# A change to a kernel

A Trainium2 kernel in Tile. Each change is traced through the code before it is run; then its result is given, and at the end why.

## The inputs

From the reference program:

~~~python
kernel_name = 'mk_hybrid_d1_jaxref_r8_485be2'
~~~

The reference program's inputs, by name, type and shape:

~~~text
L0_attn_a_x: float32 [16, 256, 128]
L0_attn_a_w_qkv: float32 [128, 384]
L0_attn_a_w_out: float32 [128, 128]
L0_attn_a_head_scales: float32 [8]
L0_attn_b_Wq: float32 [128, 128]
L0_attn_b_Wk: float32 [128, 128]
L0_attn_b_Wv: float32 [128, 128]
L0_ffn_Wr: float32 [8, 128]
L0_ffn_br: float32 [8]
L0_ffn_W1: float32 [8, 512, 128]
L0_ffn_b1: float32 [8, 512]
L0_ffn_W2: float32 [8, 128, 512]
L0_ffn_b2: float32 [8, 128]
L0_ffn_gamma: float32 [128]
L0_ffn_beta: float32 [128]
~~~

## The kernel

This version passes the check below. Parts that the changes do not touch are left out, as marked.

~~~python
import math
from contextlib import ExitStack
import concourse.bass as bass
import concourse.tile as tile
from concourse import mybir
from concourse.masks import make_causal_mask, make_identity
from concourse._compat import with_exitstack
F32 = mybir.dt.float32
I32 = mybir.dt.int32
AF = mybir.ActivationFunctionType
ALU = mybir.AluOpType
AX = mybir.AxisListType
ENG = mybir.EngineType
PSUM = bass.MemoryType.PSUM
DRAM = bass.MemoryType.DRAM
P = 128
T = 256
NT = T // P
C = 128
HA, DA = 8, 16
# ... lines 21 to 27 stand in the diff
EPS = 1e-5
NEG = -1e30
LAG = {"a": 7, "b": 11}
def tiles_of(ct):
    return 2 * ct + E - 1
# ... lines 33 to 36 left out
C_LT = C_G + E
C_I = C_LT + E * E
C_N = C_I + NEM
@with_exitstack
def block_kernel(
    ctx: ExitStack,
    tc: tile.TileContext,
    x: bass.AP,
    wqT_a: bass.AP,
    wk_a: bass.AP,
    wv_a: bass.AP,
    wo_a: bass.AP,
    hs: bass.AP,
    wq_b: bass.AP,
    wk_b: bass.AP,
    wv_b: bass.AP,
    wr: bass.AP,
    br: bass.AP,
    we: bass.AP,
    gamma: bass.AP,
    beta: bass.AP,
    cst: bass.AP,
    out: bass.AP,
):
    nc = tc.nc
    NBE = x.shape[0] // T
    assert sum(CHUNKS) == NBE
    const = ctx.enter_context(tc.tile_pool(name="const", bufs=1))
    work = ctx.enter_context(tc.tile_pool(name="work", bufs=2))
# ... lines 66 to 73 stand in the diff
        before, open_ = pool_last
        if group is None or (open_ and open_[0][1] != group):
            before = [j for j, _ in open_] or before
            open_ = []
        for j in before:
            tc.add_manual_dep(i.ins, j.name, NOSYNC, reason="order of the source")
        if group is None:
            pool_last[:] = [[i.ins], []]
        else:
            pool_last[:] = [before, open_ + [(i.ins, group)]]
        return i
    xb = [const.tile([P, NT, C], F32, name=f"x{b}") for b in range(NBE)]
    def load_x(b):
        nc.sync.dma_start(
            out=xb[b], in_=x[b * T:(b + 1) * T, :].rearrange("(t p) c -> p t c", p=P)
        )
    def loaded(name, ap, eng=nc.sync):
        t = const.tile(list(ap.shape), F32, name=name)
# ... lines 92 to 97 left out
    wqk_a = const.tile([P, 2, C], F32, name="wqk_a")
# ... lines 99 to 110 left out
    os = [dpool.tile([tiles_of(NT * n) * P, C], F32, name=f"os{i}") for i, n in enumerate(CHUNKS)]
# ... lines 112 to 118 left out
    for b in range(8, NBE):
        load_x(b)
    gamma_sb = const.tile([P, C], F32, name="gamma_sb")
    nc.sync.dma_start(out=gamma_sb, in_=gamma.partition_broadcast(P))
    beta_sb = const.tile([P, C], F32, name="beta_sb")
    nc.sync.dma_start(out=beta_sb, in_=beta.partition_broadcast(P))
    wq_b_sb = loaded("wq_b_sb", wq_b)
    wqk_b = const.tile([P, 2, C], F32, name="wqk_b")
    nc.sync.dma_start(out=wqk_b[:, 1, :], in_=wk_b)
    wv_b_sb = loaded("wv_b_sb", wv_b)
    ident = const.tile([P, P], F32, name="ident")
    make_identity(nc, ident)
    cmask = const.tile([P, P], F32, name="cmask")
    make_causal_mask(nc, cmask, NEG)
    ones = const.tile([P, P], F32, name="ones")
    nc.gpsimd.memset(ones, 1.0)
    mhalf = const.tile([P, NT], F32, name="mhalf")
    nc.gpsimd.memset(mhalf, -0.5)
    mfold = const.tile([P, C], F32, name="mfold")
    nc.vector.scalar_tensor_tensor(
        out=mfold, in0=cst_sb[:, C_DD:C_DD + C], scalar=hs_sb[:, 0:1],
        in1=cst_sb[:, C_ID:C_ID + C], op0=ALU.mult, op1=ALU.add,
    )
    wq_ps = ps_mm.tile([P, C], F32, tag="mm", name="wq_ps")
    nc.tensor.matmul(wq_ps, lhsT=wqT_a_sb, rhs=mfold, start=True, stop=True)
# ... lines 144 to 169 stand in the diff
                ALU.subtract, ALU.mult,
            )
    def transposed(src, n):
        ps = ps_mm.tile([P, T], F32, tag="mm", name=f"tp_{n}")
        for t in range(NT):
            nc.tensor.transpose(ps[:, t * P:(t + 1) * P], src[:, t, :], ident)
        dst = work.tile([P, T], F32, tag="xT2", name=f"xT2_{n}", bufs=3)
        nc.scalar.copy(dst, ps)
        return dst
    class Unit:
        def __init__(self, kind, b):
            self.kind, self.b, self.n = kind, b, f"{kind}{b}"
            self.causal = kind == "a"
            self.nh, self.d = (HA, DA) if self.causal else (HB, DB)
            self.nq = self.nh // 4
# ... lines 185 to 204 stand in the diff
            wqk = wqk_a if self.causal else wqk_b
            ps = ps_mm.tile([P, 2, T], F32, tag="mm", name=f"pj_{self.n}")
            for w in range(2):
                nc.tensor.matmul(
                    ps[:, w, :], lhsT=wqk[:, w, :], rhs=self.xnT, start=True, stop=True
# ... lines 210 to 223 stand in the diff
                nc.tensor.matmul(
                    ps[:, t, :], lhsT=self.xnT[:, t * P:(t + 1) * P], rhs=wv,
                    start=True, stop=True,
                )
# ... lines 228 to 230 left out
            )
        def scores(self, k):
            quad, pair = divmod(k, 2)
            if k == 0:
# ... lines 235 to 241 stand in the diff
            for t, col, nk in blocks:
                def part(t=t, col=col, nk=nk):
                    for j in range(2):
                        r = 32 * (2 * pair + j)
                        nc.tensor.matmul(
                            ps[:, j, col:col + nk],
                            lhsT=qT[r:r + self.d, t * P:(t + 1) * P],
                            rhs=kT[r:r + self.d, 0:nk],
                            start=True, stop=True,
                        )
                parts.append(part)
            def after():
                heads = slice(2 * k, 2 * k + 2)
                if self.causal:
                    dg = ps.rearrange("p j (a k) -> p j a k", k=P)[:, :, 0:3:2, :]
                    nc.vector.tensor_tensor(
                        dg, dg,
                        cmask.unsqueeze(1).unsqueeze(1).to_broadcast([P, 2, 2, P]), ALU.add,
                    )
                    for t, col, nk in blocks:
                        nc.vector.tensor_reduce(
                            self.m[:, t, heads], ps[:, :, col:col + nk],
                            axis=AX.X, op=ALU.max, negate=True,
                        )
                else:
                    nc.vector.tensor_reduce(
                        self.m[:, :, heads].rearrange("p t j -> p j t"),
                        ps.rearrange("p j (t k) -> p j t k", k=T),
                        axis=AX.X, op=ALU.max, negate=True,
                    )
            return parts, after
        def shift(self):
            ps = ps_mm.tile([self.nh, T], F32, tag="mm", name=f"mt_{self.n}")
            for t in range(NT):
# ... lines 276 to 289 stand in the diff
            parts = []
            for t, col, q0 in blocks:
                def part(t=t, col=col, q0=q0):
                    for j in range(2):
                        r = 32 * (2 * pair + j)
                        nc.tensor.matmul(
                            ps[:, j, col:col + T - q0],
                            lhsT=kT[r:r + d1, t * P:(t + 1) * P],
                            rhs=qT[r:r + d1, q0:T],
                            start=True, stop=True,
                        )
                parts.append(part)
            def after():
                w = 2 * T - P if self.causal else 2 * T
                pT = work.tile([P, 2, 512], F32, tag="pT", name=f"pT_{self.n}_{k}", bufs=6)
                nc.scalar.activation(pT[:, :, 0:w], ps[:, :, 0:w], AF.Exp)
                if self.causal:
                    dg = pT.rearrange("p j (a k) -> p j a k", k=P)[:, :, 0:3:2, :]
                    pooled(nc.gpsimd.affine_select(
# ... lines 309 to 313 left out
        def weighted(self, qp):
            ps = ps_mm.tile([P, 2, T], F32, tag="mm", name=f"av_{self.n}_{qp}")
            for i in range(2):
                quad = 2 * qp + i
                for t in range(NT):
                    q0 = P if self.causal and t == 1 else 0
                    for j in range(4):
                        nc.tensor.matmul(
                            ps[32 * j:32 * j + 32, i, q0:T],
                            lhsT=self.va[:, t, quad * 4 + j, :],
                            rhs=self.pT[2 * quad + j // 2]
                            [:, j % 2, t * T:t * T + T - q0],
                            start=(t == 0), stop=(t == 1),
                        )
            av = work.tile([P, 2, T], F32, tag="avs", name=f"avs_{self.n}_{qp}", bufs=4)
            nc.scalar.copy(av, ps)
            self.avs[qp] = av
        def end_a(self):
            d = DA
            ps = ps_mm.tile([P, 2, 2, P], F32, tag="mm", name=f"ot_{self.n}")
# ... lines 334 to 341 left out
            on = work.tile([P, 2, C], F32, tag="on", name=f"on_{self.n}")
# ... lines 343 to 348 left out
            pt = ps_mm.tile([P, T], F32, tag="mm", name=f"onp_{self.n}")
# ... lines 350 to 355 left out
            py = ps_mm.tile([P, 2, C], F32, tag="mm", name=f"y_{self.n}")
# ... lines 357 to 362 left out
        def end_b(self, t):
            d = DB
            if t == 0:
                self.on = work.tile([P, 2, C], F32, tag="on", name=f"on_{self.n}")
            ps = ps_mm.tile([P, 4, P], F32, tag="mm", name=f"ot_{self.n}_{t}")
            for quad in range(4):
                nc.tensor.transpose(
                    ps[:, quad, :], self.avs[quad // 2][:, quad % 2, t * P:(t + 1) * P], ident
                )
            pv = ps.rearrange("p q (j s) -> p (q j) s", s=32)
            rec = small.tile([P, HB], F32, tag="rec", name=f"rec_{self.n}_{t}")
            nc.vector.reciprocal(rec, pv[:, :, d])
            nc.vector.tensor_tensor(
                self.on[:, t, :].rearrange("p (h d) -> p h d", d=d), pv[:, :, 0:d],
                rec.unsqueeze(2).to_broadcast([P, HB, d]), ALU.mult,
            )
            if t == 1:
                pooled(nc.gpsimd.tensor_tensor(xb[self.b], self.on, xb[self.b], ALU.add))
    class Chunk:
        def __init__(self, layer, c):
            self.layer, self.c, self.n = layer, c, f"{layer}{c}"
            self.b0 = sum(CHUNKS[:c])
            self.nb = CHUNKS[c]
            self.ct = NT * self.nb
            self.ne = tiles_of(self.ct)
            self.nbt = (self.ne + TB - 1) // TB
            self.xs, self.os = xs[c], os[c]
            self.tgt, self.tgtT = {}, {}
# ... lines 391 to 399 stand in the diff
            if self.lg is None:
                self.lg = small.tile(
                    [P, self.ct, E], F32, tag="rl", name=f"rl_{self.n}", bufs=2
                )
            tT = self.tgtT.pop(b)
            ps = ps_mm.tile([P, NT, E], F32, tag="mm", name=f"lg_{self.n}_{b}")
            for t in range(NT):
                nc.tensor.matmul(
                    ps[:, t, :], lhsT=tT[:, t * P:(t + 1) * P], rhs=wr_sb,
                    start=True, stop=True,
                )
            t0 = (b - self.b0) * NT
            nc.vector.tensor_tensor(
# ... lines 413 to 419 stand in the diff
            def best(lg, i):
                m = small.tile([P, CT], F32, tag=f"rm{i}", name=f"rm{i}_{self.n}", bufs=1)
                nc.vector.tensor_reduce(m, lg, axis=AX.X, op=ALU.max)
                eq = small.tile(shape, F32, tag="req", name=f"req{i}_{self.n}", bufs=2)
                nc.vector.tensor_tensor(
                    eq, lg, m.unsqueeze(2).to_broadcast(shape), ALU.is_equal
                )
                nc.vector.tensor_tensor(eq, eq, desc, ALU.mult)
                k = small.tile([P, CT], F32, tag="rk", name=f"rk{i}_{self.n}", bufs=2)
                nc.vector.tensor_reduce(k, eq, axis=AX.X, op=ALU.max)
                one = small.tile(shape, F32, tag=f"one{i}", name=f"one{i}_{self.n}", bufs=2)
                nc.vector.tensor_tensor(
# ... lines 432 to 449 stand in the diff
            nc.vector.tensor_scalar(wa, ex, 1.0, None, ALU.add)
            nc.vector.reciprocal(wa, wa)
            nc.vector.tensor_tensor(self.w[:, 1, :], ex, wa, ALU.mult)
        def count(self):
            n = self.ct * E
            ps = ps_mm.tile([n, P], F32, tag="mm", name=f"dt_{self.n}")
# ... lines 456 to 458 left out
            tot = small.tile([n, P], F32, tag="dtot", name=f"dtot_{self.n}", bufs=1)
            nc.vector.tensor_copy(tot, ps)
            self.tot = tot
        def ranks(self):
            n, tot = self.ct * E, self.tot
            ps = ps_mm.tile([P, n + E], F32, tag="mm", name=f"dr_{self.n}")
# ... lines 465 to 471 left out
            nc.tensor.matmul(
                ps[:, n:n + E], lhsT=tot, rhs=cst_sb[0:n, C_G:C_G + E], start=True, stop=True
            )
            rk = small.tile([P, n + E], F32, tag="drk", name=f"drk_{self.n}", bufs=1)
            nc.vector.tensor_copy(rk, ps)
# ... lines 477 to 483 stand in the diff
            nc.vector.tensor_tensor(
                cmp, rk[:, k8:k8 + E].unsqueeze(2).to_broadcast(shape),
                cst_sb[:, C_I:C_I + CT].unsqueeze(1).to_broadcast(shape), ALU.is_gt,
            )
            nt = small.tile([P, E], F32, tag="dn", name=f"dn_{n}", bufs=1)
            nc.vector.tensor_reduce(nt, cmp, axis=AX.X, op=ALU.add)
            shape = [P, E, E]
            lt = small.tile(shape, F32, tag="dl", name=f"dl_{n}", bufs=1)
            nc.vector.tensor_tensor(
                lt, nt.unsqueeze(1).to_broadcast(shape),
                cst_sb[:, C_LT:C_LT + E * E].rearrange("p (a b) -> p a b", b=E), ALU.mult,
            )
            off = small.tile([P, E], F32, tag="do", name=f"do_{n}", bufs=1)
            nc.vector.tensor_reduce(off, lt, axis=AX.X, op=ALU.add)
            shape = [P, CT, E]
            at = small.tile(shape, F32, tag="dA", name=f"dA_{n}", bufs=1)
            nc.vector.tensor_tensor(
# ... lines 501 to 514 stand in the diff
            )
            shape = [P, ne, E]
            cmp = small.tile(shape, F32, tag="dp", name=f"dp_{n}", bufs=1)
            nc.vector.tensor_tensor(
                cmp, cst_sb[:, C_I:C_I + ne].unsqueeze(2).to_broadcast(shape),
                end.unsqueeze(1).to_broadcast(shape), ALU.is_ge,
            )
            te = small.tile([P, ne], F32, tag="dq", name=f"dq_{n}", bufs=1)
            nc.vector.tensor_reduce(te, cmp, axis=AX.X, op=ALU.add)
            ti = small.tile([P, ne], I32, tag="dti", name=f"dti_{n}", bufs=2)
            nc.vector.tensor_scalar(ti, te, float(E - 1), None, ALU.min)
            self.ti = ti
        def scatter(self, t, k):
            i = nc.gpsimd.indirect_dma_start(
                out=self.xs, out_offset=bass.IndirectOffsetOnAxis(
                    ap=self.idx[:, k, t:t + 1], axis=0),
                in_=self.tgt[t // NT][:, t % NT, :], in_offset=None,
                bounds_check=self.ne * P - 1, oob_is_err=False,
            )
            g = f"sc_{self.n}"
# ... lines 535 to 554 stand in the diff
                in_=self.xs[b * TB * P:(b * TB + k) * P, :].rearrange("(j p) c -> p j c", p=P),
            )
            self.s[f"x{b}"] = x4
        def turn_rows(self, b):
            k = min(TB, self.ne - b * TB)
            x4 = self.s.pop(f"x{b}")
            ps = ps_mm.tile([P, TB * P], F32, tag="mm", name=f"xt_{self.n}_{b}")
            for j in range(k):
                nc.tensor.transpose(ps[:, j * P:(j + 1) * P], x4[:, j, :], ident)
            xT = work.tile([P, TB * P], F32, tag="xT", name=f"xT_{self.n}_{b}")
            nc.vector.tensor_copy(xT[:, 0:k * P], ps[:, 0:k * P])
            self.s[f"xT{b}"] = xT
# ... lines 567 to 573 stand in the diff
                    ps[:, f, :], lhsT=w[:, f * P:(f + 1) * P],
                    rhs=self.s[f"xT{b}"][:, j * P:(j + 1) * P], start=True, stop=True,
                )
            for f in range(NF):
                bias = w[:, W_B1 + f:W_B1 + f + 1]
                if f == NF - 1:
                    nc.vector.tensor_scalar(hT[:, f, :], ps[:, f, :], bias, 0.0, ALU.add, ALU.max)
# ... lines 581 to 583 left out
        def down(self, i):
            b, j = divmod(i, TB)
            w, hT = self.s.pop(f"w{i}"), self.s.pop(f"h{i}")
            ps = ps_mm.tile([P, C], F32, tag="mm", name=f"o_{self.n}_{i}")
            for f in range(NF):
                nc.tensor.matmul(
                    ps, lhsT=hT[:, f, :], rhs=w[:, W_2 + f * C:W_2 + (f + 1) * C],
# ... lines 591 to 611 stand in the diff
                b, j = divmod(i, TB)
# ... lines 613 to 717 stand in the diff
        for k in range(u.pairs):
            s_at[slot + k] = (u, k)
# ... lines 720 to 774 stand in the diff
                if ps:
                    ps[t]()
                if pt:
                    pt[t]()
            if fs:
# ... lines 780 to 797 stand in the diff
        dtype=np.float32,
    ) / np.sqrt(3.0, dtype=np.float32)
    c = np.zeros((P, C_N), np.float32)
# ... lines 801 to 805 left out
    c[:, C_DESC:C_DESC + E] = np.arange(E, 0, -1, dtype=np.float32)
    i = np.arange(P)
    c[:, C_U:C_U + P] = i[:, None] < i
    same = i[:, None] % E == i % E
    c[:, C_L:C_L + P] = same & (i[:, None] // E < i // E)
    c[:, C_G:C_G + E] = i[:, None] % E == i[:E]
    c[:, C_LT:C_LT + E * E] = (P * (i[:E, None] > i[:E])).reshape(-1)
    c[:, C_I:C_I + NEM] = P * np.arange(NEM)
    return c
def kernel(**inputs):
# ... lines 816 to 838 left out
        ], axis=2),
# ... lines 840 to 845 left out
    args = [
        nc.dram_tensor(k, v.shape, mybir.dt.from_np(v.dtype), kind="ExternalInput").ap()
        for k, v in arrays.items()
    ]
    args.append(nc.dram_tensor("out_dram", (x.size // C, C), F32, kind="ExternalOutput").ap())
# ... lines 851 to 854 left out
~~~

## The check

Each version is built for the chip and then run in the instruction-level simulator with its race detector on. The run must end, and the outputs must be finite and agree with the reference within bounds. A version can fail by a data race, a semaphore race, a deadlock, NaN or inf, wrong values, a read of memory that it has not written, or a refusal by the build. The simulator fills memory that was never written with NaN and refuses most reads of bytes that still belong to an earlier tile. Tile gives a tile its slot at its first write; tiles of one tag take their slots in the order in which the code first writes them, while other ready work may be reordered; a deadlock over slots is found when the kernel is built.

## Change 1, to the kernel above

~~~diff
--- before.py
+++ after.py
@@ -21,7 +21,7 @@
 HB, DB = 16, 8
 E, F = 8, 512
 NF = F // P
-CHUNKS = (3, 5, 5, 3)
+CHUNKS = (3, 4, 6, 3)
 CTM = NT * max(CHUNKS)
 TB = 4
 W_2, W_B2, W_B1, W_N = F, 2 * F, 2 * F + C, 2 * F + C + NF
@@ -66,8 +66,8 @@
     small = ctx.enter_context(tc.tile_pool(name="small", bufs=4))
     dpool = ctx.enter_context(tc.tile_pool(name="dram", bufs=1, space=DRAM))
     ps_att = ctx.enter_context(tc.tile_pool(name="ps_att", bufs=2, space=PSUM))
-    ps_h = ctx.enter_context(tc.tile_pool(name="ps_h", bufs=2, space=PSUM))
-    ps_mm = ctx.enter_context(tc.tile_pool(name="ps_mm", bufs=2, space=PSUM))
+    ps_mm = ctx.enter_context(tc.tile_pool(name="ps_mm", bufs=4, space=PSUM))
+    ctx.enter_context(tc.manual_schedule(engines={ENG.PE, ENG.DVE, ENG.Activation, ENG.SP}))
     NOSYNC = mybir.DependencyInfo(mybir.DependencyClass.NoSync, mybir.DependencyReason.DATA)
     pool_last = [[], []]
     def pooled(i, group=None):
@@ -144,26 +144,30 @@
     nc.vector.tensor_copy(wqk_a[:, 0, :], wq_ps)
     nc.vector.tensor_scalar(wqk_b[:, 0, :], wq_b_sb, 1.0 / math.sqrt(DB), None, ALU.mult)
     NQK = 3
-    qk_big = [const.tile([P, 2, HB // 4, T], F32, name=f"qk{i}") for i in range(NQK)]
+    qk_big = [const.tile([P, HB // 4, 2, T], F32, name=f"qk{i}") for i in range(NQK)]
     v_big = [const.tile([P, NT, HB, 32], F32, name=f"v{i}") for i in range(NQK)]
     def cleared(kind, i):
         d = DA if kind == "a" else DB
-        nc.vector.memset(qk_big[i][:, 1, :, :], 1.0)
+        nc.vector.memset(qk_big[i][:, :, 1, :], 1.0)
         pooled(nc.gpsimd.memset(v_big[i], 0.0))
         pooled(nc.gpsimd.memset(v_big[i][:, :, :, d:d + 1], 1.0))
     for i in range(NQK):
         cleared("a", i)
+    qk_mem = [dpool.tile([P, 2 * T], F32, name=f"qkm{i}") for i in range(3)]
     order_b = [(NQK - 1 + b) % NQK for b in range(NBE)]
-    def layernorm(src, dst, n):
-        st = small.tile([P, NT, 6], F32, tag="st", name=f"st_{n}")
-        mv = small.tile([P, NT, 2], F32, tag="mv", name=f"mv_{n}")
+    def statistics(src, n):
+        st = small.tile([P, NT, 6], F32, tag="st", name=f"st_{n}", bufs=6)
+        mv = small.tile([P, NT, 2], F32, tag="mv", name=f"mv_{n}", bufs=6)
         for t in range(NT):
             nc.vector.bn_stats(st[:, t, :], src[:, t, :])
         for t in range(NT):
             nc.vector.bn_aggr(mv[:, t, :], st[:, t, :])
-        r = small.tile([P, NT], F32, tag="lnr", name=f"lnr_{n}")
+        r = small.tile([P, NT], F32, tag="lnr", name=f"lnr_{n}", bufs=6)
         pooled(nc.gpsimd.tensor_scalar(r, mv[:, :, 1], EPS, None, ALU.add))
         pooled(nc.gpsimd.tensor_tensor(r, r, mhalf, ALU.pow))
+        return mv, r
+    def normed(src, dst, stats):
+        mv, r = stats
         for t in range(NT):
             nc.vector.tensor_scalar(
                 dst[:, t, :], src[:, t, :], mv[:, t, 0:1], r[:, t:t + 1],
@@ -185,20 +189,21 @@
             self.pairs = self.nh // 2
             if self.causal:
                 i, half = divmod(b % (2 * NQK), 2)
-                self.qk = qk_big[i][:, :, 2 * half:2 * half + 2, :]
+                self.qk = qk_big[i][:, 2 * half:2 * half + 2, :, :]
                 self.va = v_big[i][:, :, HA * half:HA * half + HA, :]
             else:
                 i = order_b[b]
                 self.qk, self.va = qk_big[i], v_big[i]
                 if b < NQK:
                     self.clear = i
+            self.mem = b % len(qk_mem)
             self.pT = {}
             self.avs = {}
         def norm(self):
-            if not self.causal and self.b < NQK:
-                cleared("b", self.clear)
+            self.st = statistics(xb[self.b], self.n)
+        def norm2(self):
             self.xn = work.tile([P, NT, C], F32, tag="xn", name=f"xn_{self.n}")
-            layernorm(xb[self.b], self.xn, self.n)
+            normed(xb[self.b], self.xn, self.st)
         def turn(self):
             self.xnT = transposed(self.xn, self.n)
         def project(self):
@@ -210,14 +215,24 @@
                 )
             sg = work.tile([P, 2, T], F32, tag="qks", name=f"qks_{self.n}")
             nc.scalar.copy(sg, ps)
-            d = self.d
-            for h in range(self.nh):
-                quad, j = divmod(h, 4)
-                nc.scalar.dma_start(
-                    out=self.qk[32 * j:32 * j + d, :, quad, :],
-                    in_=sg[h * d:(h + 1) * d, :, :],
+            self.sg = sg
+        def spread(self):
+            nc.sync.dma_start(
+                out=qk_mem[self.mem].rearrange("p (w t) -> p w t", w=2), in_=self.sg
+            )
+        def spread2(self):
+            d, nq = self.d, self.nq
+            src = qk_mem[self.mem].rearrange(
+                "(q j i) w -> j i q w", q=nq, j=4
+            )
+            for j in range(4):
+                nc.sync.dma_start(
+                    out=self.qk[32 * j:32 * j + d].rearrange("i q w t -> i q (w t)"),
+                    in_=src[j],
                 )
         def values(self):
+            if not self.causal and self.b < NQK:
+                cleared("b", self.clear)
             ps = ps_mm.tile([P, NT, C], F32, tag="mm", name=f"v_{self.n}")
             wv = wv_a_sb if self.causal else wv_b_sb
             for t in range(NT):
@@ -235,7 +250,7 @@
                 self.m = small.tile(
                     [P, NT, self.nh], F32, tag="m", name=f"m_{self.n}", bufs=3
                 )
-            qT, kT = self.qk[:, 0, quad, :], self.qk[:, 1, quad, :]
+            qT, kT = self.qk[:, quad, 0, :], self.qk[:, quad, 1, :]
             ps = ps_att.tile([P, 2, 512], F32, tag="att", name=f"s_{self.n}_{k}")
             blocks = ((0, 0, P), (1, P, T)) if self.causal else ((0, 0, T), (1, T, T))
             parts = []
@@ -276,14 +291,16 @@
                 nc.tensor.transpose(ps[:, t * P:(t + 1) * P], self.m[:, t, :], ident)
             ms = work.tile([self.nh, T], F32, tag="ms", name=f"ms_{self.n}")
             nc.scalar.copy(ms, ps)
+            self.ms = ms
+        def shift2(self):
             for quad in range(self.nq):
-                nc.scalar.dma_start(
-                    out=self.qk[self.d::32, 0, quad, :],
-                    in_=ms[4 * quad:4 * quad + 4, :],
+                nc.sync.dma_start(
+                    out=self.qk[self.d::32, quad, 0, :],
+                    in_=self.ms[4 * quad:4 * quad + 4, :],
                 )
         def weights(self, k):
             quad, pair = divmod(k, 2)
-            qT, kT = self.qk[:, 0, quad, :], self.qk[:, 1, quad, :]
+            qT, kT = self.qk[:, quad, 0, :], self.qk[:, quad, 1, :]
             d1 = self.d + 1
             ps = ps_att.tile([P, 2, 512], F32, tag="att", name=f"st_{self.n}_{k}")
             blocks = ((0, 0, 0), (1, T, P)) if self.causal else ((0, 0, 0), (1, T, 0))
@@ -391,9 +408,14 @@
             self.s = {}
             self.lg = None
         def norm(self, b):
+            self.s[f"st{b}"] = statistics(xb[b], f"{self.n}_{b}")
+        def norm2(self, b):
             t = work.tile([P, NT, C], F32, tag="tgt", name=f"tgt_{self.n}_{b}", bufs=12)
-            layernorm(xb[b], t, f"{self.n}_{b}")
+            normed(xb[b], t, self.s.pop(f"st{b}"))
             self.tgt[b - self.b0] = t
+            pooled(nc.gpsimd.tensor_tensor(
+                xb[b], xb[b], beta_sb.unsqueeze(1).to_broadcast([P, NT, C]), ALU.add
+            ))
         def turn(self, b):
             self.tgtT[b] = transposed(self.tgt[b - self.b0], f"{self.n}_{b}")
         def logits(self, b):
@@ -413,7 +435,7 @@
                 self.lg[:, t0:t0 + NT, :], ps,
                 br_sb.unsqueeze(1).to_broadcast([P, NT, E]), ALU.add,
             )
-        def route(self):
+        def route(self, which):
             CT = self.ct
             shape = [P, CT, E]
             desc = cst_sb[:, C_DESC:C_DESC + E].unsqueeze(1).to_broadcast(shape)
@@ -432,18 +454,23 @@
                     one, eq, k.unsqueeze(2).to_broadcast(shape), ALU.is_equal
                 )
                 return m, one
-            m1, one1 = best(self.lg, 0)
-            lg2 = small.tile(shape, F32, tag="rl2", name=f"rl2_{self.n}", bufs=1)
-            nc.vector.scalar_tensor_tensor(
-                out=lg2, in0=one1, scalar=NEG, in1=self.lg, op0=ALU.mult, op1=ALU.add
-            )
-            m2, one2 = best(lg2, 1)
-            self.one = (one1, one2)
+            if which == 0:
+                self.m1, self.one1 = best(self.lg, 0)
+                self.lg2 = small.tile(shape, F32, tag="rl2", name=f"rl2_{self.n}", bufs=1)
+                nc.vector.scalar_tensor_tensor(
+                    out=self.lg2, in0=self.one1, scalar=NEG, in1=self.lg,
+                    op0=ALU.mult, op1=ALU.add,
+                )
+                return
+            self.m2, self.one2 = best(self.lg2, 1)
+            self.one = (self.one1, self.one2)
             m = small.tile(shape, F32, tag="dm", name=f"dm_{self.n}", bufs=1)
-            nc.vector.tensor_tensor(m, one1, one2, ALU.add)
+            nc.vector.tensor_tensor(m, self.one1, self.one2, ALU.add)
             self.m = m
+        def gates(self):
+            CT = self.ct
             ex = small.tile([P, CT], F32, tag="rex", name=f"rex_{self.n}", bufs=1)
-            nc.vector.tensor_tensor(ex, m2, m1, ALU.subtract)
+            nc.vector.tensor_tensor(ex, self.m2, self.m1, ALU.subtract)
             nc.scalar.activation(ex, ex, AF.Exp)
             self.w = small.tile([P, 2, CT], F32, tag="rw", name=f"rw_{self.n}", bufs=3)
             wa = self.w[:, 0, :]
@@ -477,7 +504,6 @@
             self.rk = rk
         def slots(self):
             CT, n, rk = self.ct, self.n, self.rk
-            ne = self.ne
             k8 = CT * E
             shape = [P, E, CT]
             cmp = small.tile(shape, F32, tag="dc", name=f"dc_{n}", bufs=1)
@@ -501,14 +527,18 @@
                 at, rk[:, 0:k8].rearrange("p (t e) -> p t e", e=E),
                 off.unsqueeze(1).to_broadcast(shape), ALU.add,
             )
-            idx = small.tile([P, 2, CT], I32, tag="didx", name=f"didx_{n}", bufs=3)
-            for k in range(2):
-                sl = small.tile(shape, F32, tag="dsl", name=f"dsl_{n}{k}", bufs=2)
-                nc.vector.tensor_tensor(sl, at, self.one[k], ALU.mult)
-                sf = small.tile([P, CT], F32, tag="dsf", name=f"dsf_{n}{k}", bufs=2)
-                nc.vector.tensor_reduce(sf, sl, axis=AX.X, op=ALU.add)
-                nc.vector.tensor_copy(idx[:, k, :], sf)
-            self.idx = idx
+            self.idx = small.tile([P, 2, CT], I32, tag="didx", name=f"didx_{n}", bufs=3)
+            self.at, self.nt, self.off = at, nt, off
+            self.places(0)
+        def places(self, k):
+            CT, n = self.ct, self.n
+            sl = small.tile([P, CT, E], F32, tag="dsl", name=f"dsl_{n}{k}", bufs=2)
+            nc.vector.tensor_tensor(sl, self.at, self.one[k], ALU.mult)
+            sf = small.tile([P, CT], F32, tag="dsf", name=f"dsf_{n}{k}", bufs=2)
+            nc.vector.tensor_reduce(sf, sl, axis=AX.X, op=ALU.add)
+            nc.vector.tensor_copy(self.idx[:, k, :], sf)
+        def owners(self):
+            n, ne, nt, off = self.n, self.ne, self.nt, self.off
             end = small.tile([P, E], F32, tag="de", name=f"de_{n}", bufs=1)
             nc.vector.scalar_tensor_tensor(
                 out=end, in0=nt, scalar=float(P), in1=off, op0=ALU.mult, op1=ALU.add
@@ -535,20 +565,28 @@
             tc.declare_no_dep(i.ins, group=g, reason="each row is written once")
             tc.add_to_no_dep_group(g, i.ins)
             pooled(i, g)
-        def load(self, b):
+        def registers(self, b):
             k = min(TB, self.ne - b * TB)
-            regs = nc.values_load_multi_w_load_instructions(
+            self.regs = nc.values_load_multi_w_load_instructions(
                 self.ti[0:1, b * TB:b * TB + k], engines=[ENG.SP],
                 min_val=0, max_val=E - 1,
                 skip_runtime_bounds_check_because="a minimum with E - 1 of a count",
             )[1]
-            for j in range(k):
-                w = work.tile([P, W_N], F32, tag="we", name=f"we_{self.n}_{b * TB + j}", bufs=6)
-                nc.sync.dma_start(
-                    out=w,
-                    in_=we[bass.ds(regs[j], 1), :, :].rearrange("a p w -> (a p) w"),
-                )
-                self.s[f"w{b * TB + j}"] = w
+        def load(self, i):
+            if i >= self.ne:
+                return
+            b, j = divmod(i, TB)
+            if j == 0:
+                self.registers(b)
+            w = work.tile([P, W_N], F32, tag="we", name=f"we_{self.n}_{i}", bufs=6)
+            nc.sync.dma_start(
+                out=w, in_=we[bass.ds(self.regs[j], 1), :, :].rearrange("a p w -> (a p) w")
+            )
+            self.s[f"w{i}"] = w
+        def rows(self, b):
+            if b >= self.nbt:
+                return
+            k = min(TB, self.ne - b * TB)
             x4 = work.tile([P, TB, C], F32, tag="x4", name=f"x4_{self.n}_{b}", bufs=2)
             nc.sync.dma_start(
                 out=x4[:, 0:k, :],
@@ -567,7 +605,7 @@
         def up(self, i):
             b, j = divmod(i, TB)
             w = self.s[f"w{i}"]
-            ps = ps_h.tile([P, NF, P], F32, tag="h", name=f"h_{self.n}_{i}")
+            ps = ps_mm.tile([P, NF, P], F32, tag="mm", name=f"h_{self.n}_{i}")
             hT = work.tile([P, NF, P], F32, tag="hT", name=f"hT_{self.n}_{i}", bufs=3)
             for f in range(NF):
                 nc.tensor.matmul(
@@ -591,21 +629,25 @@
                     start=(f == 0), stop=(f == NF - 1),
                 )
             if j == 0:
-                self.s["o4"] = work.tile([P, TB, C], F32, tag="o4", name=f"o4_{self.n}_{b}")
-            nc.vector.tensor_tensor(self.s["o4"][:, j, :], ps, w[:, W_B2:W_B2 + C], ALU.add)
+                self.s["out"] = work.tile([P, TB, C], F32, tag="o4", name=f"o4_{self.n}_{b}")
+            nc.vector.tensor_tensor(self.s["out"][:, j, :], ps, w[:, W_B2:W_B2 + C], ALU.add)
+            self.s[f"o{b}"] = self.s["out"]
+        def store(self, b):
             k = min(TB, self.ne - b * TB)
-            if j == k - 1:
-                nc.sync.dma_start(
-                    out=self.os[b * TB * P:(b * TB + k) * P, :]
-                    .rearrange("(j p) c -> p j c", p=P),
-                    in_=self.s["o4"][:, 0:k, :],
-                )
+            nc.sync.dma_start(
+                out=self.os[b * TB * P:(b * TB + k) * P, :].rearrange("(j p) c -> p j c", p=P),
+                in_=self.s.pop(f"o{b}")[:, 0:k, :],
+            )
+        AHEAD = 4
+        def begin(self):
+            for i in range(self.AHEAD):
+                self.load(i)
+                if i == 0:
+                    self.rows(0)
+            self.rows(1)
         def steps(self):
             def first():
-                self.load(0)
                 self.turn_rows(0)
-                if self.nbt > 1:
-                    self.load(1)
                 self.up(0)
             yield first
             for i in range(1, self.ne + 1):
@@ -613,105 +655,131 @@
                 def one(i=i, b=b, j=j):
                     if i < self.ne:
                         self.up(i)
-                    if j == 0 and b + 1 < self.nbt and b > 0:
-                        self.load(b + 1)
+                    if j == 1 and b > 0:
+                        self.store(b - 1)
                 def two(i=i, b=b, j=j):
                     self.down(i - 1)
+                    self.load(i + self.AHEAD - 1)
                     if j == 2 and b + 1 < self.nbt:
                         self.turn_rows(b + 1)
+                        self.rows(b + 2)
+                    if i == self.ne:
+                        for q in range(self.nbt):
+                            if f"o{q}" in self.s:
+                                self.store(q)
                 yield one
                 yield two
-        def gather(self, b, k):
+        def gather(self, b, k, t):
             q = b - self.b0
-            r = work.tile([P, NT, C], F32, tag=f"r{k}", name=f"r{k}_{self.n}_{b}")
-            for t in range(NT):
-                pooled(nc.gpsimd.indirect_dma_start(
-                    out=r[:, t, :], out_offset=None, in_=self.os,
-                    in_offset=bass.IndirectOffsetOnAxis(
-                        ap=self.idx[:, k, q * NT + t:q * NT + t + 1], axis=0),
-                    bounds_check=self.ne * P - 1, oob_is_err=False,
-                ))
-            self.s[f"r{k}_{b}"] = r
+            if t == 0:
+                self.s[f"r{k}_{b}"] = work.tile(
+                    [P, NT, C], F32, tag=f"r{k}", name=f"r{k}_{self.n}_{b}"
+                )
+            pooled(nc.gpsimd.indirect_dma_start(
+                out=self.s[f"r{k}_{b}"][:, t, :], out_offset=None, in_=self.os,
+                in_offset=bass.IndirectOffsetOnAxis(
+                    ap=self.idx[:, k, q * NT + t:q * NT + t + 1], axis=0),
+                bounds_check=self.ne * P - 1, oob_is_err=False,
+            ))
         def combine(self, b):
             q = b - self.b0
-            y = work.tile([P, NT, C], F32, tag="y", name=f"y_{self.n}_{b}")
-            for t in range(NT):
-                for k in range(2):
+            y = work.tile([P, NT, C], F32, tag="y", name=f"y_{self.n}_{b}", bufs=3)
+            for k in range(2):
+                for t in range(NT):
                     nc.vector.scalar_tensor_tensor(
                         out=y[:, t, :], in0=self.s[f"r{k}_{b}"][:, t, :],
                         scalar=self.w[:, k, q * NT + t:q * NT + t + 1],
                         in1=(y if k else self.tgt[q])[:, t, :], op0=ALU.mult, op1=ALU.add,
                     )
-            layernorm(y, y, f"{self.n}_{b}y")
-            shape = [P, NT, C]
-            pooled(nc.gpsimd.tensor_tensor(
-                y, y, gamma_sb.unsqueeze(1).to_broadcast(shape), ALU.mult
-            ))
-            pooled(nc.gpsimd.tensor_tensor(
-                y, y, beta_sb.unsqueeze(1).to_broadcast(shape), ALU.add
-            ))
-            pooled(nc.gpsimd.tensor_tensor(xb[b], xb[b], y, ALU.add))
-            if self.layer == "D":
-                nc.sync.dma_start(
-                    out=out[b * T:(b + 1) * T, :].rearrange("(t p) c -> p t c", p=P),
-                    in_=xb[b],
-                )
+            self.s[f"y{b}"] = y, statistics(y, f"{self.n}_{b}y")
+        def combine2(self, b):
+            y, (mv, r) = self.s.pop(f"y{b}")
+            for t in range(NT):
+                nc.vector.scalar_tensor_tensor(
+                    out=y[:, t, :], in0=y[:, t, :], scalar=mv[:, t, 0:1], in1=gamma_sb,
+                    op0=ALU.subtract, op1=ALU.mult,
+                )
+            for t in range(NT):
+                nc.vector.scalar_tensor_tensor(
+                    out=xb[b][:, t, :], in0=y[:, t, :], scalar=r[:, t:t + 1],
+                    in1=xb[b][:, t, :], op0=ALU.mult, op1=ALU.add,
+                )
+        def write(self, b):
+            nc.sync.dma_start(
+                out=out[b * T:(b + 1) * T, :].rearrange("(t p) c -> p t c", p=P), in_=xb[b]
+            )
     due = {}
+    now = [0]
     combined = set()
-    ready = []
-    active = {"steps": None, "chunk": None}
-    now = [0]
-    def at(slot, fn):
-        due.setdefault(max(slot, now[0] + 1), []).append(fn)
+    moves = []
+    queue = []
+    active = [None]
+    def moves_in(t):
+        return 2 if t % 2 and t < 2 * start_of["b", CHUNKS[0]] else 1
+    def at(half, fn):
+        due.setdefault(max(half, now[0] + 1), []).append(fn)
+    class Work:
+        def __init__(self, ch, by):
+            self.ch, self.by, self.ready, self.begun = ch, by, None, None
+            self.steps, self.left = ch.steps(), 2 * ch.ne + 1
+    def gathered(ch):
+        later, moves[:] = moves[:], []
+        for b in range(ch.b0, ch.b0 + ch.nb):
+            for k in range(2):
+                for t in range(NT):
+                    moves.append(lambda b=b, k=k, t=t: ch.gather(b, k, t))
+            def then(b=b):
+                at(now[0] + 4, lambda: ch.combine(b))
+                def last():
+                    ch.combine2(b)
+                    combined.add((ch.layer, b))
+                at(now[0] + 7, last)
+                if ch.layer == "D":
+                    at(now[0] + 9, lambda: ch.write(b))
+            moves.append(("then", then))
+        moves.extend(later)
     def expert_step():
-        if active["steps"] is None:
-            if not ready or ready[0][0] > now[0]:
-                return False
-            active["chunk"] = ready.pop(0)[1]
-            active["steps"] = active["chunk"].steps()
-            active["left"] = 2 * active["chunk"].ne + 1
-        fn = next(active["steps"], None)
-        if fn is None:
-            ch = active["chunk"]
-            active["steps"] = None
-            slot = now[0] + 1
-            for b in range(ch.b0, ch.b0 + ch.nb):
+        if active[0] is None:
+            if not queue or queue[0].begun is None or now[0] < queue[0].begun + 3:
+                return
+            active[0] = queue.pop(0)
+        w = active[0]
+        next(w.steps)()
+        w.left -= 1
+        if w.left == 0:
+            active[0] = None
+            gathered(w.ch)
+    def expert_loads():
+        if queue and queue[0].begun is None and queue[0].ready is not None:
+            if now[0] >= queue[0].ready and (active[0] is None or active[0].left <= 4):
+                queue[0].ch.begin()
+                queue[0].begun = now[0]
+    def finished(b, chunk, work_):
+        s = now[0]
+        at(s + 1, lambda: chunk.norm(b))
+        at(s + 4, lambda: chunk.norm2(b))
+        at(s + 5, lambda: chunk.turn(b))
+        at(s + 7, lambda: chunk.logits(b))
+        if b == chunk.b0 + chunk.nb - 1:
+            at(s + 8, lambda: chunk.route(0))
+            at(s + 9, lambda: chunk.route(1))
+            at(s + 11, chunk.count)
+            at(s + 12, chunk.ranks)
+            at(s + 13, chunk.slots)
+            def scatters():
                 for k in range(2):
-                    at(slot, lambda b=b, k=k: ch.gather(b, k))
-                    slot += 1
-                def last(b=b):
-                    ch.combine(b)
-                    combined.add((ch.layer, b))
-                at(slot + 1, last)
-            return expert_step()
-        fn()
-        active["left"] -= 1
-        return True
-    def finished(kind, b, chunk):
-        s = now[0] + 1
-        at(s, lambda: chunk.norm(b))
-        at(s + 1, lambda: chunk.turn(b))
-        at(s + 2, lambda: chunk.logits(b))
-        if b == chunk.b0 + chunk.nb - 1:
-            at(s + 3, chunk.route)
-            at(s + 4, chunk.count)
-            at(s + 5, chunk.ranks)
-            at(s + 6, chunk.slots)
-            n = 0
-            for t in range(chunk.ct):
-                for k in range(2):
-                    at(s + 7 + n // 2, lambda t=t, k=k: chunk.scatter(t, k))
-                    n += 1
-            at(s + 7 + (n + 1) // 2, lambda: ready.append((now[0] + 1, chunk)))
-    chunk_of = {}
-    for layer in "BD":
-        for c in range(len(CHUNKS)):
-            ch = Chunk(layer, c)
-            for b in range(ch.b0, ch.b0 + ch.nb):
-                chunk_of[layer, b] = ch
-    seq = []
-    slot = 6
-    units = [Unit(k, b) for k in "ab" for b in range(NBE)]
+                    for t in range(chunk.ct):
+                        moves.append(lambda t=t, k=k: chunk.scatter(t, k))
+                def then():
+                    work_.ready = now[0] + 2
+                moves.append(("then", then))
+            at(s + 13, scatters)
+            at(s + 14, lambda: chunk.places(1))
+            at(s + 15, chunk.owners)
+            at(s + 16, chunk.gates)
+    seq = [("a", b) for b in range(NBE)] + [("b", b) for b in range(NBE)]
+    units = [Unit(*u) for u in seq]
+    slot = 10
     s_at, st_at = {}, {}
     for u in units:
         u.start = slot
@@ -720,55 +788,63 @@
             st_at[slot + k + LAG[u.kind]] = (u, k)
         slot += u.pairs
     last_slot = slot + LAG["b"]
+    start_of = {(u.kind, u.b): u.start for u in units}
+    chunk_of = {}
+    for layer in "BD":
+        for c in range(len(CHUNKS)):
+            ch = Chunk(layer, c)
+            by = 2 * (start_of["b", ch.b0] - 16) if layer == "B" else 2 * last_slot
+            w = Work(ch, by)
+            queue.append(w)
+            for b in range(ch.b0, ch.b0 + ch.nb):
+                chunk_of[layer, b] = ch, w
+    spare = [w for w in queue if w.ch.layer == "D" and w.ch.c >= len(CHUNKS) - 2]
     for u in units:
-        S = u.start
-        if u.kind == "b":
-            def norm(u=u):
-                while ("B", u.b) not in combined:
-                    wait_for(u)
-                u.norm()
-        else:
-            norm = u.norm
-        at(S - 5, norm)
-        at(S - 4, u.turn)
-        at(S - 3, u.project)
-        at(S - 2, u.values)
-        at(S + u.pairs, u.shift)
+        S, lag = 2 * u.start, 2 * LAG[u.kind]
+        def norm(u=u):
+            assert u.kind == "a" or ("B", u.b) in combined, (u.n, now[0] // 2)
+            u.norm()
+        at(S - 18, norm)
+        at(S - 15, u.norm2)
+        at(S - 14, u.turn)
+        at(S - 12, u.project)
+        at(S - 10, u.spread)
+        at(S - 9, u.values)
+        at(S - 8, u.spread2)
+        at(S + 2 * u.pairs, u.shift)
+        at(S + 2 * u.pairs + 2, u.shift2)
         for qp in range(u.nq // 2):
-            at(S + LAG[u.kind] + 4 * qp + 5, lambda u=u, qp=qp: u.weighted(qp))
-        e = S + LAG[u.kind] + u.pairs + 2
-        ch = chunk_of["B" if u.kind == "a" else "D", u.b]
+            at(S + lag + 8 * qp + 9, lambda u=u, qp=qp: u.weighted(qp))
+        e = S + lag + 2 * u.pairs + 3
         if u.kind == "a":
             at(e, u.end_a)
             at(e + 1, u.end_a2)
-            def end(u=u, ch=ch):
+            def end(u=u):
                 u.end_a3()
-                finished(u.kind, u.b, ch)
-            at(e + 2, end)
+                finished(u.b, *chunk_of["B", u.b])
+            at(e + 3, end)
         else:
             at(e, lambda u=u: u.end_b(0))
-            def end(u=u, ch=ch):
+            def end(u=u):
                 u.end_b(1)
-                finished(u.kind, u.b, ch)
+                finished(u.b, *chunk_of["D", u.b])
             at(e + 1, end)
-    def wait_for(u):
-        raise RuntimeError(f"{u.n} in slot {now[0]} waits for the experts")
-    PACE, TAIL = 2.25, 4.0
-    start_of = {(u.kind, u.b): u.start for u in units}
     def pace():
-        if now[0] >= last_slot:
-            return TAIL
-        ch = active["chunk"]
-        if active["steps"] is None or ch.layer == "D":
-            return PACE
-        left = start_of["b", ch.b0] - 10 - now[0]
-        return max(PACE, active["left"] / max(left, 1))
-    credit = [0.0]
-    def run():
-        while now[0] < last_slot or due or ready or active["steps"] is not None:
-            i = now[0]
-            s = s_at.get(i)
-            st = st_at.get(i)
+        t = now[0]
+        if t >= 2 * last_slot:
+            return 2.0
+        rate, total = 0.0, 0
+        for w in ([active[0]] if active[0] else []) + queue:
+            if w in spare:
+                continue
+            total += w.left
+            rate = max(rate, total / max(w.by - t, 1))
+        return rate
+    credit = 0.0
+    while now[0] < 2 * last_slot or due or moves or queue or active[0]:
+        i, half = divmod(now[0], 2)
+        if half == 0:
+            s, st = s_at.get(i), st_at.get(i)
             ps, fs = s[0].scores(s[1]) if s else ([], None)
             pt, ft = st[0].weights(st[1]) if st else ([], None)
             for t in range(2):
@@ -780,18 +856,22 @@
                 fs()
             if ft:
                 ft()
-            fns = due.pop(i, [])
-            credit[0] += pace()
-            n = int(credit[0])
-            credit[0] -= n
-            for k in range(max(n, len(fns))):
-                if k < len(fns):
-                    fns[k]()
-                if k < n:
-                    expert_step()
-            now[0] += 1
-    with tc.manual_schedule(engines={ENG.PE}):
-        run()
+        n = moves_in(now[0])
+        while moves and (n > 0 or isinstance(moves[0], tuple)):
+            m = moves.pop(0)
+            if isinstance(m, tuple):
+                m[1]()
+            else:
+                m()
+                n -= 1
+        expert_loads()
+        credit = min(credit + pace(), 3.0)
+        while credit >= 1.0:
+            expert_step()
+            credit -= 1.0
+        for fn in due.pop(now[0], []):
+            fn()
+        now[0] += 1
 def _constants(np):
     dirs = np.array(
         [[(i >> 2 & 1) * 2 - 1, (i >> 1 & 1) * 2 - 1, (i & 1) * 2 - 1] for i in range(HA)],
~~~

### Trace

1. The hunks in order.
- `CHUNKS = (3, 4, 6, 3)`: resizes `ct` to 6, 8, 12, 6 and `ne` to 19, 23, 31, 19.
- Pools: `ps_h` goes and `ps_mm` gets 4 buffers. PE, DVE, Activation and SP now follow source order for the whole kernel.
- `qk_big` becomes quad, w, T. DRAM tiles `qk_mem` are new.
- `layernorm` splits into `statistics` and `normed`. Tags st, mv and lnr get 6 buffers.
- Unit gains `spread`, `spread2` and `shift2` on SP. The b clear moves to `values`.
- Chunk: beta is added to `xb` early, routing is split, and loads go per tile with `AHEAD = 4`. Stores, gathers and combines are split.
- The driver works in half slots with a queue, `moves` and a new pace.

2. PSUM. `ps_att` is 2 tiles of 4 KiB, which is 4 banks. `ps_mm` is 4 tiles of at most 2 KiB, which is 4 banks. That makes 8, the whole 16 KiB the Trainium skill gives a partition. The tile `ps` in `up` is 4*128 fp32, one bank. For ct = 12, `dr` is 96 + 8 columns and `dt` is 96 partitions; both fit.

3. Does the spread place heads correctly? `"(q j i) w -> j i q w"` with j=4 gives i = 16 for nq=2 and i = 8 for nq=4, so row (4q+j)d+i goes to partition 32j+i, quad q. The removed loop used h = 4*quad + j in the same way. On the SBUF side dim 0 alone steps partitions, and (w t) is contiguous as T directly follows w. Row d of K keeps the 1.0 of `memset(qk_big[i][:, :, 1, :], 1.0)`, and row d of Q is written by `shift2`. For a unit, `shift2` is at S+10 and weights start at S+14; for b, S+18 and S+22. Written before read.

4. The moved clear. b0 uses qk2, b1 qk0, b2 qk1, with `values` at halves 139, 155, 171. The last a users end their `weighted` calls at about 131, 147 and 163. `spread2` comes one half after the clear, so data lands on top of it.

5. Arithmetic of the combine. `norm2` adds beta to `xb` after `normed` has read it. `combine2` forms (y-mean)*gamma, then times r plus `xb`. This equals the old sum. Operands are SBUF fp32 with [P,1] scalars.

6. Expert pipeline slots. `we` has 6: when a chunk has 4 steps left, down(ne-3) is done, so two weights live, and `begin` adds four; exactly 6. `two` loads i+3 only after `down(i-1)`, so at most 4 are live inside a chunk. `x4` has 2: rows(b+2) follows turn_rows(b+1). `o4`: block b is first written in two(4b+1), after store(b-1) in one(4b+1). For ne=19, store(3) is at i=17 and store(4) at i=19. Steps number 2*ne+1, matching `left`.

7. Timing. a units start at slot 10+4b, b units at 74+8b, and `last_slot` is 213. An a unit finishes at half 48+8b, with its `tgt` first written at 52+8b; b units finish at 190+16b, with `tgt` at 194+16b. Chunk B0 scatters 12 moves over 78..85 (1 and 2 by turns), is ready at 87 and steps from 90. The pace is 39/26 toward by=116. As `rate` is left/(by-t), the last half before `by` empties the chunk, so it ends at 115. Gathers run 116..118 for b0, combine at 122, combined at 125. Unit b0's `norm` asserts at 130. Met.

8. B1: its scatters begin at 110, yield to B0's gathers, and it is ready about 130. 47 steps from 133 to 163. Gathers for b3 close at 166, combine 170, combined 173; the assertion for b3 is at 178. B2: 24 scatters are interrupted by B1's gathers, ready about 186, 63 steps to 227 at 1.6 per half, under the cap of 3. After 196 one move per half: b7 closes at 231, combined 238, assert 242. B3 ends near 290, well before 338. All assertions hold.

9. `tgt` has 12 slots while DVE is in order: does every 13th write follow a combine? B b12 at 148 needs b0 (122). B b15 at 172 needs b3 (170). D b0 at 194 needs b4 (173). D b3 at 242 needs b7 (235). D b9 at 338 needs B b13 (about 300). D b12 at 386 needs D b0 (about 360). D b15 at 434 needs D b3: chunk D1 has by=426, ends at 425, gathers 426..429, combine at 433. That is one half before 434. No cycle, though with little margin.

10. Gathers on `r0`/`r1`, 2 buffers: at 1.5 moves per half, the first gather of the third block (121) is traced before the combine of the first (122). The Pool queue, ordered by `pooled`, then stalls until that combine. Does any DVE instruction between them need a later Pool one? `normed` uses r traced three halves earlier. The chunk `norm` at 121 reads `xb` finished at 120, ahead of the gather. The pooled `memset` in `values` at 171 precedes the gather at 172. For B1 the pairs are 169/170 and 172/173, with `norm` of b15 at 169 reading what was finished at 168. No cycle appears.

11. Remaining tags. `didx` (3): D0 at 235 needs B1's gathers (174); D1 at 299 needs B2's (251). `dti` (2): D0's owners at 237 need B2's loads, ended by 227; D1's at 301 need B3's, ended by about 290. `rw` (3) follows likewise. `pT` (6): at most 5 live. mv and lnr: `combine` to `combine2` spans 3 halves, so a few of 6 are live.

12. New reads. `places(1)` at s+14 writes idx[:,1] and the k=1 scatters come only after all k=0 ones. `ti` from `owners` at s+15 precedes `begin`. m1 and m2 live until `gates` at s+16. The DRAM fill of `xs` and the size NEM stand in lines left out and cannot be judged.

13. Weighing. No definite fault was found. The riskiest access is the thirteenth-back reuse of `tgt` by D b15 at 434, closed by `at(now[0] + 4, lambda: ch.combine(b))` landing at 433. Should something fail, a slot deadlock at build is the likeliest. The forecast is a pass.

Verdict before the run: it passes the check (chance of passing: 80 in 100).

### Result

The version passed the check. It also gave the right result on a Trainium2 chip.

## Why change 1 passed

A near version deadlocked:

~~~text
DeadlockException: Deadlock detected!
Tile tgt_B3_15_4476 (needed by I-4477, InstTensorScalarPtr from kernel.py::172) is waiting for a slot of tag 'tgt' of pool 'work' (bufs=12); all of that tag's slots are held by tgt_B1_3_1210, tgt_B1_4_1430, tgt_B1_5_1628, tgt_B1_6_1937, tgt_B1_7_2255, tgt_B2_10_3035, tgt_B2_11_3216, tgt_B2_12_3378, tgt_B2_8_2568, tgt_B2_9_2809, tgt_B3_13_3752, tgt_B3_14_4203.
If the tiles on a line above must be live at the same time, raise bufs= for their tag or give some of them another tag.
  line 920, in kernel: with tile.TileContext(nc) as tc:
~~~

From that version to this one (the hunks that bear on the fault; 9 others are left out):

~~~diff
--- before.py
+++ after.py
@@ -22,5 +22,5 @@
 E, F = 8, 512
 NF = F // P
-CHUNKS = (3, 5, 5, 3)
+CHUNKS = (3, 4, 6, 3)
 CTM = NT * max(CHUNKS)
 TB = 4
@@ -712,12 +715,14 @@
     queue = []
     active = [None]
-    MOVES = 1
+    def moves_in(t):
+        return 2 if t % 2 and t < 2 * start_of["b", CHUNKS[0]] else 1
     def at(half, fn):
         due.setdefault(max(half, now[0] + 1), []).append(fn)
     class Work:
         def __init__(self, ch, by):
-            self.ch, self.by, self.ready = ch, by, None
+            self.ch, self.by, self.ready, self.begun = ch, by, None, None
             self.steps, self.left = ch.steps(), 2 * ch.ne + 1
     def gathered(ch):
+        later, moves[:] = moves[:], []
         for b in range(ch.b0, ch.b0 + ch.nb):
             for k in range(2):
@@ -733,15 +738,21 @@
                     at(now[0] + 9, lambda: ch.write(b))
             moves.append(("then", then))
+        moves.extend(later)
     def expert_step():
         if active[0] is None:
-            if not queue or queue[0].ready is None or queue[0].ready > now[0]:
+            if not queue or queue[0].begun is None or now[0] < queue[0].begun + 3:
                 return
-            active[0] = queue.pop(0); print("start",active[0].ch.n,now[0]//2,"by",active[0].by//2)
+            active[0] = queue.pop(0)
         w = active[0]
         next(w.steps)()
         w.left -= 1
         if w.left == 0:
-            active[0] = None; print("done",w.ch.n,now[0]//2)
+            active[0] = None
             gathered(w.ch)
+    def expert_loads():
+        if queue and queue[0].begun is None and queue[0].ready is not None:
+            if now[0] >= queue[0].ready and (active[0] is None or active[0].left <= 4):
+                queue[0].ch.begin()
+                queue[0].begun = now[0]
     def finished(b, chunk, work_):
         s = now[0]
@@ -793,5 +803,5 @@
         S, lag = 2 * u.start, 2 * LAG[u.kind]
         def norm(u=u):
-            if not(u.kind == "a" or ("B", u.b) in combined): print("LATE",u.n, now[0] // 2)
+            assert u.kind == "a" or ("B", u.b) in combined, (u.n, now[0] // 2)
             u.norm()
         at(S - 18, norm)
@@ -847,5 +857,5 @@
             if ft:
                 ft()
-        n = MOVES
+        n = moves_in(now[0])
         while moves and (n > 0 or isinstance(moves[0], tuple)):
             m = moves.pop(0)
~~~

The place most likely to break is the 12-slot tag `tgt`. DVE follows source order, so a 13th first write traced before the combine that frees its slot can never run.

The near version's message names this: `tgt_B3_15` waits while `tgt_B1_3` to `tgt_B3_14` hold all 12. Block 15's `norm2` falls at half 172 and needs block 3's combine first.

In the near version B1 had five blocks (`CHUNKS = (3, 5, 5, 3)`), hence 20 scatters at `MOVES = 1`, traced about halves 128 to 147 behind B0's gathers. Its gathers were then appended behind B2's scatters, so block 3's combine comes near 185 by hand count, after 172.

Here B1 has four blocks, `moves_in` gives two moves on odd halves before half 196, and `later, moves[:] = moves[:], []` with `moves.extend(later)` puts gathers ahead of waiting scatters. B1 steps through halves 133 to 163, block 3's gathers close at 166, and `at(now[0] + 4, lambda: ch.combine(b))` traces the combine at 170, two halves before 172.

The slot rule comes from the check's text and the message, the halves from the printed code; those of the near version assume that its left-out hunks do not move them. Which of these edits would suffice alone is not run.

The trace in hindsight. Step 9 decided it, resting on steps 7 and 8: block 15's `tgt` write at 172 against block 3's combine at 170, the same pair the message names in the near version. Recounted: D b15 at 434 against D b3's combine at 433 holds too, and is the tighter margin, as step 13 says. Step 13 names only the `at(now[0] + 4` line, for D b15; B b15's margin rests also on the gather priority and `moves_in`, used in steps 7 and 8. The pass settles the slot and assertion doubts for this schedule. The fill of `xs` and the size NEM stood in left-out lines, as step 12 said; the result shows no failure there.

To carry over. When a hand-made schedule keeps an engine in source order, compute for each tag the trace time of the write that reuses a slot and of the last read that frees it, including the time queued moves take. Recount when chunk sizes, move rate or queue order change.
